# A change to a kernel

A Trainium2 kernel in raw Bass. Each change is traced through the code before it is run; then its result is given, and at the end why.

## The inputs

From the reference program:

~~~python
kernel_name = 'mk_vit_tower_d1_tok_img768_r4_e8acd8'
~~~

The reference program's inputs, by name, type and shape:

~~~text
x: float32 [64, 3, 224, 224]
L0_tok_freq_weight_h: float32 [16]
L0_tok_freq_weight_w: float32 [9]
L0_tok_proj_w: float32 [192, 432]
L0_tok_proj_b: float32 [192]
L0_tok_cls_token: float32 [1, 1, 192]
L0_tok_position_embeddings: float32 [1, 197, 192]
L0_attn_A_re: float32 [192, 64]
L0_attn_A_im: float32 [192, 64]
L0_attn_B_mat: float32 [192, 64]
L0_attn_C_mat: float32 [192, 64]
L0_attn_delta: float32 [192]
L0_ffn_router_w: float32 [192, 8]
L0_ffn_w_gate: float32 [8, 192, 192]
L0_ffn_w_up: float32 [8, 192, 192]
L0_ffn_w_down: float32 [8, 192, 192]
L0_ffn_ws_gate: float32 [192, 768]
L0_ffn_ws_up: float32 [192, 768]
L0_ffn_ws_down: float32 [768, 192]
L0_ffn_sg_w: float32 [192, 1]
L0_ffn_sg_b: float32 [1]
~~~

## The kernel

This version passes the check below. Parts that the changes do not touch are left out, as marked.

~~~python
from contextlib import ExitStack
import numpy as np
import concourse.bass as bass
from concourse import mybir
F32 = mybir.dt.float32
F16 = mybir.dt.float16
U32 = mybir.dt.uint32
ALU = mybir.AluOpType
ACT = mybir.ActivationFunctionType
B, C, IMG, P = 64, 3, 224, 16
SIDE = IMG // P
NPATCH = SIDE * SIDE
HALF = NPATCH // 2
SEQ = NPATCH + 1
D = 192
DH = D // 2
KH, KW = P, P // 2 + 1
NFREQ = KH * KW
FCH = NFREQ // 2
NST = 64
E, HE, HS = 8, 192, 768
EPS = 1e-5
SCALE = 16.0
GI = 4
# ... lines 25 to 32 stand in the diff
CG = 8
NCG = D // CG
TC = NPATCH
# ... lines 36 to 42 stand in the diff
LAST_NT = 3
NBLK = NTOK // BT + 1
# ... lines 45 to 72 left out
def pixel_fold():
# ... lines 74 to 81 left out
    first = [p for p, _ in pairs] + selfs[:2]
    second = [q for _, q in pairs] + selfs[:2]
    return first, second, len(pairs), selfs[2:]
def dft_constants():
    first, _, npairs, rest = pixel_fold()
    kh, kw = np.meshgrid(np.arange(KH), np.arange(KW), indexing="ij")
    kh, kw = kh.reshape(-1), kw.reshape(-1)
    def col(p):
        return np.cos(2 * np.pi * ((kh * p[0] + kw * p[1]) % P) / P) / P
# ... lines 91 to 108 stand in the diff
def pieces_of(region, shapes):
    views, at = [], 0
# ... lines 111 to 119 left out
    assert at <= region.shape[1]
    return views
# ... lines 122 to 128 stand in the diff
    queue.dma_start(tile[HALF:HALF + 1].rearrange("p q c t -> p (q c) t"),
                    bass.AP(taps.tensor, n * (CG * RW) + SKIP, [(RW * D, 1), (RW, CG), (1, TC)])).then_inc(landed, 16)
def embed(nc, io, u, area, taps, resid, mixed, consts, early_in, row_out, yc, spare, weights):
    with ExitStack() as ctx:
        def sb(name, shape, dt=F32):
            return ctx.enter_context(nc.sbuf_tensor(name, shape, dt))
        def sem(name):
            return ctx.enter_context(nc.semaphore(name))
        free = [u[:, k, b:b + B // 4].rearrange("p b d -> p (b d)") for k in range(2) for b in (B // 2, 3 * B // 4)]
        ssm, v, p, q, t1, t2, t4, t8, t14, ta, tb = pieces_of(
# ... lines 139 to 141 left out
        sr, si = pieces_of(free[2], ((2, KA // 2, DH),) * 2)
        zpd, = pieces_of(free[3], ((2, DH, KA),))
# ... lines 144 to 153 stand in the diff
        hc = sb("hc", [3, D])
        cst = sb("cst", [3, 6])
        cmv = sb("cmv", [3, 2])
        cve = sb("cve", [3, 1])
# ... lines 158 to 344 stand in the diff
            for c in range(C):
                for k in range(2):
                    nc.tensor.matmul(psw[:, c // 2, (c % 2) * D:(c % 2 + 1) * D], fa[0:FCH, k, :], pws[0:FCH, k, c, :],
# ... lines 348 to 352 left out
            last.then_inc(s["wps_ready"], 1)
            def tap_products(g, m):
                half, n = divmod((g - KG) * GI + m, NCG // 2)
                part = slice(half * NST, (half + 1) * NST)
                ch = slice(n * CG, (n + 1) * CG)
                for k in range(2):
                    last = nc.tensor.matmul(psk[g % 2][:, m], zpd[part, k, ch].rearrange("n d a -> n (d a)"),
                                            zqd[part, k, ch].rearrange("n d b -> n (d b)"),
# ... lines 361 to 389 stand in the diff
        def _(dve):
            n = [0]
# ... lines 392 to 407 left out
            def twice(o, t):
                nc.vector.tensor_scalar(p[:, 0], t[:, 0], 2.0, None, ALU.add)
                step(nc.vector.tensor_copy(p[:, 1], t[:, 1]))
                cmul(o, t, p)
# ... lines 412 to 424 left out
            def coefficients():
# ... lines 426 to 437 left out
                tt(q[:, 2], q[:, 3], q[:, 2], ALU.subtract)
                nc.vector.tensor_tensor(zp[:, 0, 0], q[:, 0], v[:, 0], ALU.mult)
                tt(zp[:, 1, 0], q[:, 2], v[:, 0], ALU.mult)
# ... lines 441 to 474 stand in the diff
                    dve.sem_inc(s["powers_ready"], 1)
            def fold(g):
                for c in range(C):
                    n = C * g + c
# ... lines 479 to 501 stand in the diff
                for n in range(2 * GI):
# ... lines 503 to 513 stand in the diff
            step(nc.vector.tensor_scalar(v, v, 1.0 / 16, None, ALU.mult))
            order = 8
            step(nc.vector.tensor_scalar(p, v, 1.0 / order, None, ALU.mult))
            step(nc.vector.tensor_scalar(p[:, 0], p[:, 0], 1.0, None, ALU.add))
            dve.wait_ge(s["loaded_w"], 64)
            step(nc.vector.scalar_tensor_tensor(out=fw[0:FCH], in0=freq[0:FCH, 0], scalar=SCALE, in1=freq[0:FCH, 1],
                                                op0=ALU.mult, op1=ALU.mult))
# ... lines 521 to 553 stand in the diff
                                           op0=ALU.mult, op1=ALU.mult).then_inc(s["yc_ready"], 1)
def store_mixed(queue, y, mixed, n, done, first, last):
    for q in range(2):
        rows = mixed[2 * n + q].rearrange("(b l) d -> b (l d)", l=SEQ)[first:last, DQ:SEQ * DQ]
        queue.dma_start(rows, y[q * B + first:q * B + last].rearrange("p l d -> p (l d)")).then_inc(done, 16)
def mix(nc, u, area, y_stored, taps, mixed, early_in, row_out, spare, block_stored, io, weights):
    with ExitStack() as ctx:
        def sb(name, shape, dt=F32):
            return ctx.enter_context(nc.sbuf_tensor(name, shape, dt))
        def sem(name):
            return ctx.enter_context(nc.semaphore(name))
# ... lines 565 to 570 left out
        ps = ctx.enter_context(nc.psum_tensor("conv", [128, 4, 512], F32))
        t_in = [sem(f"t_in{i}") for i in range(NTAP)]
        conv0, conv1, y0, y1 = (sem(n) for n in ("conv0", "conv1", "y0", "y1"))
        block = ctx.enter_context(nc.Block())
# ... lines 575 to 577 left out
        def _(sp):
# ... lines 579 to 624 left out
        def _(act):
            for n in range(NCG):
                if n == HG:
                    act.wait_ge(y0, HG)
                    act.wait_ge(y1, HG)
                    store_mixed(act, y[0], mixed, 0, block_stored, 0, FIRST_IMAGES)
                act.wait_ge(conv0, n + 1)
                nc.scalar.mul(out_view(n, 0), sums(n, 0), 1.0 / SCALE).then_inc(y0, 1)
            act.wait_ge(y0, NCG)
            act.wait_ge(y1, NCG)
            store_mixed(act, y[1], mixed, 1, block_stored, 0, BLOCK_IMAGES)
            store_mixed(act, y[1], mixed, 1, y_stored, BLOCK_IMAGES, FIRST_IMAGES)
        @block.vector
        def _(dve):
            for n in range(NCG):
                dve.wait_ge(conv1, n + 1)
                nc.vector.tensor_scalar(out_view(n, 1), sums(n, 1), 1.0 / SCALE, None, ALU.mult).then_inc(y1, 1)
# ... lines 642 to 645 left out
    at, width = weight_pieces()[n]
    queue.dma_start(weights["stage"][n % 2][:, 0:width], io["w_all"][:, at:at + width]).then_inc(weights["in"][n % 2], 16)
def load_constants(nc, io, ctx):
    def sb(name, shape, dt=F32):
        return ctx.enter_context(nc.sbuf_tensor(name, shape, dt))
    k = {"w_r": sb("wrf", [128, 2, E + 1]),
         "ident": sb("ident", [128, 128], F16),
         "tri": sb("tri", [128, 128], F16),
         "iota": sb("iota", [128, NT, E]),
         "sgb": sb("sgb", [128, NT, E + 1]),
         "ids": sb("ids", [128, (NBLK + 1) * NT], U32),
         "ctab": sb("ctab", [128, table_fields()[1]]),
# ... lines 658 to 684 left out
    at = n - (0, OWN, OWN + SPARE)[part]
    return t["sums"][part][:, at:at + nt]
def shared_expert(nc, io, t, spare, area, block_stored, y_stored, weights, resid, mixed, routed, out, consts):
    with ExitStack() as ctx:
        def sb(name, shape, dt=F32):
            return ctx.enter_context(nc.sbuf_tensor(name, shape, dt))
        def sem(name):
            return ctx.enter_context(nc.semaphore(name))
        w, ident = t["w"], t["ident"]
# ... lines 694 to 696 left out
        wrf, tri, ids, ctab = (consts[n] for n in ("w_r", "tri", "ids", "ctab"))
        ones = sb("ones", [128, 128], F16)
        fields, _ = table_fields()
# ... lines 700 to 703 left out
        iota, sgb = consts["iota"], consts["sgb"]
        mhalf = sb("mhalf2", [128, NT, 1])
        eps = sb("eps2", [128, NT, 1])
# ... lines 707 to 717 left out
        mv = sb("mv2", [128, NT, 2])
        ve = sb("ve2", [128, NT, 1])
        rs = sb("rs2", [128, NT, 1])
        nm = sb("nm2", [128, NT, 1])
        nb = sb("nb2", [128, NT, 1])
# ... lines 723 to 774 left out
        block = ctx.enter_context(nc.Block())
# ... lines 776 to 836 left out
        def _(pe):
# ... lines 838 to 866 left out
            def up(c):
# ... lines 868 to 870 left out
                for k, (ps, done) in enumerate(((psg, "g_ps"), (psu, "u_ps"))):
# ... lines 872 to 876 left out
                    last.then_inc(s[done], 1)
            def down(c):
                b, m = divmod(c, NSH)
                pe.wait_ge(s["hl_ready"], c + 1)
                for t in range(NT):
# ... lines 882 to 886 left out
                    for a, (hx, k) in enumerate(prods):
                        last = nc.tensor.matmul(o, hx[m % 2][:, ts], wd[k][:, m],
# ... lines 889 to 895 stand in the diff
            router(0, NT)
# ... lines 897 to 912 left out
            for c in (NSH * NOW - 2, NSH * NOW - 1):
# ... lines 914 to 920 stand in the diff
            def normal(b, nt):
                act.wait_ge(s["nb_ready"], b + 1)
# ... lines 923 to 927 left out
            def x_high(b, nt):
# ... lines 929 to 932 left out
                nc.scalar.copy(xs[b % NR][:, 0:nt, 0:D], xn[:, 0:nt]).then_inc(s["xhi_ready"], 1)
            def x_out(b, nt):
# ... lines 935 to 942 left out
                nc.scalar.copy(xt[b % XR][:, 2, 0:nt * 128], px16[1][:, 0:nt * 128]).then_inc(s["xt_a"], 1)
            def tanh(b, nt):
                act.wait_ge(s["route"], ROUTE * b + 3)
                nc.scalar.activation(th[:, 0:nt], z[:, 0:nt], ACT.Tanh, scale=0.5).then_inc(s["th_ready"], 1)
            def silu(c):
# ... lines 948 to 950 left out
                nc.scalar.activation(sg[c % 2][:], psg[:, c % 2], ACT.Silu, scale=1.0 / SCALE).then_inc(s["sg_ready"], 1)
# ... lines 952 to 985 left out
        def _(pool):
# ... lines 987 to 991 left out
            def rstd(b, nt):
                pool.wait_ge(s["mv_ready"], b + 1)
                nc.gpsimd.tensor_tensor(ve[:, 0:nt], mv[:, 0:nt, 1:2], eps[:, 0:nt], ALU.add).then_inc(s["ve_ready"], 1)
                pool.wait_ge(s["ve_ready"], b + 1)
                if b:
                    pool.wait_ge(s["xn_ready"], b)
                nc.gpsimd.tensor_tensor(rs[:, 0:nt], ve[:, 0:nt], mhalf[:, 0:nt], ALU.pow).then_inc(s["rs_ready"], 1)
                pool.wait_ge(s["rs_ready"], b + 1)
                pool.wait_ge(s["nm_ready"], b + 1)
                nc.gpsimd.tensor_tensor(nb[:, 0:nt], nm[:, 0:nt], rs[:, 0:nt], ALU.mult).then_inc(s["nb_ready"], 1)
# ... lines 1002 to 1007 left out
            def send(b, t):
                q = b % NR
                if t == 0:
# ... lines 1011 to 1013 left out
                    nc.gpsimd.tensor_tensor(carry[:], eps[:, 0], eps[:, 0], ALU.add).then_inc(s["carried"], 1)
# ... lines 1015 to 1039 left out
                tiles_sent = sum(tiles(b) for b in range(q, NBLK, NR))
                pool.wait_ge(s[f"sent{q}"], 32 * tiles_sent)
# ... lines 1042 to 1048 stand in the diff
                dve.wait_ge(s[f"rows_in{q}"], 40 * (b - q) + 80)
                if b * NT >= OWN:
# ... lines 1051 to 1057 left out
                last.then_inc(s["stats_ready"], 1)
                dve.wait_ge(s["memsets"], 4)
                dve.wait_ge(s["stats_ready"], b + 1)
                if b:
                    dve.wait_ge(s["nb_ready"], b)
                for i in range(nt):
                    last = nc.vector.bn_aggr(mv[:, i], st[:, i])
                last.then_inc(s["mv_ready"], 1)
                dve.wait_ge(s["mv_ready"], b + 1)
                nc.vector.tensor_scalar(nm[:, 0:nt], mv[:, 0:nt, 0:1], -1.0, None, ALU.mult).then_inc(s["nm_ready"], 1)
# ... lines 1068 to 1070 left out
            def logits(b, q, nt):
                dve.wait_ge(s["lg_ps"], b + 1)
                src = psx[:, 1, 256:256 + 16 * nt].rearrange("p (t e) -> p t e", e=16)[:, :, 0:E + 1]
# ... lines 1074 to 1079 left out
                nc.vector.tensor_tensor(z[:, 0:nt, 0:1], m8[:, 0:nt, 0:1], m8[:, 0:nt, 1:2],
                                        ALU.subtract).then_inc(s["route"], 1)
# ... lines 1082 to 1177 left out
            def low(c):
                dve.wait_ge(s["hh_ready"], c + 1)
                nc.vector.tensor_tensor(hl[c % 2][:], hf[c % 2][:], hh[c % 2][:],
                                        ALU.subtract).then_inc(s["hl_ready"], 1)
# ... lines 1182 to 1237 left out
        def sb(name, shape, dt=F32):
            return ctx.enter_context(nc.sbuf_tensor("unit_" + name, shape, dt))
        w, ident = t["w"], t["ident"]
# ... lines 1241 to 1269 left out
        block = ctx.enter_context(nc.Block())
# ... lines 1271 to 1286 left out
        def _(sp):
            n = pairs(nc.sync)
            def load(i, q):
                wait(sp, "xt_ps", 2 * (i - 1))
                wait(sp, "words_ready", i - 1)
                at = table(nc.sync, 0, i)
                sp.dma_start(xu[q][:], routed[bass.ds(at, UNIT)].rearrange("(t p) d -> p t d", p=128)
                             ).then_inc(s[f"x_in{q}"], 16)
            schedule(n, sp, load)
            load(2 * n, 0)
# ... lines 1297 to 1465 left out
def finish(nc, t, weights, parts, out):
    with ExitStack() as ctx:
        def sb(name, shape, dt=F32):
            return ctx.enter_context(nc.sbuf_tensor("end_" + name, shape, dt))
# ... lines 1470 to 1486 left out
        block = ctx.enter_context(nc.Block())
# ... lines 1488 to 1496 left out
            def store(b):
                sp.wait_ge(all_added, b + 1)
                sums, lo = sums_of(t, b, tiles(b)), 0
                if b == NBLK - 1:
                    old = (NBLK - 1) * BT - LAST_START
                    sp.dma_start(out[LAST_START + old:LAST_START + 128], sums[old:128, 0]).then_inc(stored, 16)
                    lo, sums = 1, sums[:, 1:]
                    n[0] += 1
                rows = out[start(b) + lo * 128:start(b) + tiles(b) * 128].rearrange("(t p) d -> p t d", p=128)
                sp.dma_start(rows, sums).then_inc(stored, 16)
                n[0] += 1
# ... lines 1508 to 1550 left out
        def _(act):
            for c in range(CHUNKS + 1):
                if c < CHUNKS:
                    n = place(c)[2] * 128
                    act.wait_ge(g_ps, c + 1)
                    if c >= 2:
                        act.wait_ge(hf_ready, c - 1)
                    nc.scalar.activation(sg[c % 2][:, 0:n], psg[:, c % 2, 0:n], ACT.Silu,
                                         scale=1.0 / SCALE).then_inc(sg_ready, 1)
                if c >= 1:
                    n = place(c - 1)[2] * 128
                    act.wait_ge(hf_ready, c)
                    if c >= 3:
                        act.wait_ge(down_ps, c - 2)
                    nc.scalar.copy(hh[(c - 1) % 2][:, 0:n], hf[(c - 1) % 2][:, 0:n]).then_inc(hh_ready, 1)
        @block.gpsimd
        def _(pool):
            for b in range(NBLK):
                i, nt = b % RING, tiles(b)
                pool.wait_ge(y_in[i], 32 * (b // RING + 1))
                nc.gpsimd.tensor_tensor(y[i][:, 0, 0:nt], y[i][:, 0, 0:nt], y[i][:, 1, 0:nt],
                                        ALU.add).then_inc(pair_added, 1)
        @block.vector
        def _(dve):
# ... lines 1575 to 1582 left out
            def low(c):
                i, n = c % 2, place(c)[2] * 128
                dve.wait_ge(hh_ready, c + 1)
                nc.vector.tensor_tensor(hl[i][:, 0:n], hf[i][:, 0:n], hh[i][:, 0:n],
                                        ALU.subtract).then_inc(hl_ready, 1)
# ... lines 1588 to 1603 left out
            done = 0
# ... lines 1605 to 1617 left out
def build(nc, io, out):
    taps = nc.dram_tensor("taps", (D, RW), F32, kind="Internal").ap()
    resid = nc.dram_tensor("resid", (NTOK, D), F32, kind="Internal").ap()
    mixed = nc.dram_tensor("mixed", (4, NTOK, DQ), F32, kind="Internal").ap()
    routed = nc.dram_tensor("routed", (XROWS, RX // 2), U32, kind="Internal").ap()
    parts = nc.dram_tensor("parts", (2 * NTOK, D), F32, kind="Internal").ap()
    with ExitStack() as outer:
        y_stored = outer.enter_context(nc.semaphore("y_stored"))
        area = outer.enter_context(nc.sbuf_tensor("area", [128, AREA], F32))
        spare = outer.enter_context(nc.sbuf_tensor("spare", [128, NPATCH * DQ], F32))
        consts = load_constants(nc, io, outer)
        weights = {"stage": [outer.enter_context(nc.sbuf_tensor(f"stage{i}", [128, W_EXPERT], F32)) for i in range(2)],
                   "in": [outer.enter_context(nc.semaphore(f"stage_in{i}")) for i in range(2)]}
        block_stored = outer.enter_context(nc.semaphore("block_stored"))
        row_out = outer.enter_context(nc.semaphore("row_out"))
        early_in = [outer.enter_context(nc.semaphore(f"early_in{i}")) for i in range(NEARLY)]
        with ExitStack() as ctx:
            u = ctx.enter_context(nc.sbuf_tensor("u", [128, 2, B, D], F32))
            yc = ctx.enter_context(nc.sbuf_tensor("yc", [1, D], F32))
            embed(nc, io, u, area, taps, resid, mixed, consts, early_in, row_out, yc, spare, weights)
            mix(nc, u, area, y_stored, taps, mixed, early_in, row_out, spare, block_stored, io, weights)
# ... lines 1639 to 1648 stand in the diff
    return {"fa": fa, "fx": fx, "signs": signs, "iota": np.ascontiguousarray(iota),
            "ids": np.concatenate(ids, 1).astype(np.uint32), "ctab": table_constants(),
            "ident": np.eye(128, dtype=np.float16), "tri": np.triu(np.ones((128, 128)), 1).astype(np.float16)}
# ... lines 1652 to 1654 left out
    fields, at = {}, 0
# ... lines 1656 to 1670 left out
    for name, (at, width) in fields.items():
        t[:, at:at + width] = values[name]
    return t
def layout(inputs):
    g = {k.replace("L0_", ""): np.asarray(v) for k, v in inputs.items()}
    first, second, _, rest = pixel_fold()
    x = g["x"].reshape(B, C, SIDE, P, SIDE, P).transpose(1, 3, 5, 0, 2, 4).reshape(C, P * P, NG, GT)
    def pick(pix):
        return x[:, [r * P + s for r, s in pix]]
# ... lines 1680 to 1686 stand in the diff
    ww = np.tile(g["tok_freq_weight_w"], KH).reshape(2, FCH)
    a["freq"] = np.stack([wh, ww]).transpose(2, 0, 1)
    pos = g["tok_position_embeddings"][0]
    bias = np.broadcast_to(g["tok_proj_b"], (HALF, 2, D))
# ... lines 1691 to 1709 left out
    sgb = np.zeros((128, NT, E + 1), np.float32)
# ... lines 1711 to 1714 left out
def kernel(**inputs):
# ... lines 1716 to 1719 left out
    arrays, io = {}, {}
    for name, a in layout(inputs).items():
        arrays[f"in_{name}_dram"] = a
        io[name] = nc.dram_tensor(f"in_{name}_dram", a.shape, _mybir.dt.from_np(a.dtype), kind="ExternalInput").ap()
# ... lines 1724 to 1727 left out
~~~

## The check

Each version is built for the chip and then run in the instruction-level simulator with its race detector on. The run must end, and the outputs must be finite and agree with the reference within bounds. A version can fail by a data race, a semaphore race, a deadlock, NaN or inf, wrong values, a read of memory that it has not written, or a refusal by the build. The simulator fills memory that was never written with NaN and refuses most reads of bytes that still belong to an earlier tile.

## Change 1, to the kernel above

~~~diff
--- before.py
+++ after.py
@@ -25,8 +25,9 @@
 NG = B // GI
 GT = GI * NPATCH
 ROWS = 128
-NX = 18
-NSLOT = 6
+NX = 6
+NSLOT = 9
+NH = 3
 QG, RQ = 4, 32
 KA, KB = 15, 14
 KL = KA * KB
@@ -36,7 +37,7 @@
 DQ = DH // 2
 SKIP = KL - SEQ
 RW = SKIP + 1 + HALF + TC
-AREA = max(2 * NSLOT * GT, NPATCH * DQ)
+AREA = max(12 * GT, NPATCH * DQ)
 NEARLY = AREA // (CG * TC)
 NTOK = B * SEQ
 BT, NT = 512, 4
@@ -91,18 +92,18 @@
     fa = np.stack([col(p) * (1.0 if n < npairs else 0.5) for n, p in enumerate(first)], 1)
     fx = np.zeros((NFREQ, C, ROWS))
     for c in range(C):
-        for rep in range(3):
-            for k, p in enumerate(rest):
-                for j in range(QG):
-                    fx[:, c, RQ * j + rep * 6 + c * 2 + k] = col(p)
+        for k, p in enumerate(rest):
+            for j in range(QG):
+                fx[:, c, RQ * j + c * 2 + k] = col(p)
     fa = fa.reshape(2, FCH, ROWS).transpose(1, 0, 2)
     fx = fx.reshape(2, FCH, C, ROWS).transpose(1, 0, 2, 3)
     return np.ascontiguousarray(fa, np.float32), np.ascontiguousarray(fx, np.float32)
-def pixel_slots(area):
-    at = [area[:, n * GT:(n + 1) * GT] for n in range(2 * NSLOT)]
+def pixel_slots(area, spare):
+    held = AREA // GT
+    at = [area[:, n * GT:(n + 1) * GT] for n in range(held)]
+    at += [spare[:, n * GT:(n + 1) * GT] for n in range(2 * NSLOT - held)]
     return at[0::2], at[1::2]
-def load_pixels(sp, io, x_in, area, g, c):
-    xa, xb = pixel_slots(area)
+def load_pixels(sp, io, x_in, xa, xb, g, c):
     n = C * g + c
     for dst, src in ((xa, "xa"), (xb, "xb")):
         sp.dma_start(dst[n % NSLOT], io[src][g, :, c]).then_inc(x_in[n % NSLOT], 16)
@@ -122,7 +123,7 @@
 def toeplitz_slots(area):
     size = CG * TC
     return [area[0:HALF + 1, i * size:(i + 1) * size].rearrange("p (q c t) -> p q c t", q=2, c=CG // 2)
-            for i in range(NEARLY)]
+            for i in [*range(NEARLY // 2, NEARLY), *range(NEARLY // 2)]]
 def load_toeplitz(queue, taps, tile, n, landed):
     queue.dma_start(tile[0:HALF].rearrange("p q c t -> p (q c) t"),
                     bass.AP(taps.tensor, n * (CG * RW) + SKIP + 1, [(1, HALF), (RW, CG), (1, TC)])).then_inc(landed, 16)
@@ -144,10 +145,10 @@
         zp = zpd.rearrange("p k d a -> p k a d")[:, :, ::-1]
         fa, pw, pws, freq, fw = pieces_of(free[3], ((2, ROWS), (2, C, D), (2, C, D), (2, 2), (2,)))
         fx, = pieces_of(free[2], ((2, C, ROWS),))
-        w_hi = sb("w_hi", [ROWS, C + 1, D], F16)
-        w_lo = sb("w_lo", [ROWS, C, D], F16)
-        w_x = sb("w_x", [ROWS, D], F16)
-        signs = sb("signs", [ROWS, 2])
+        w32 = sb("w32", [ROWS, C + 1, D])
+        w_of = sb("w_of", [ROWS, QG, D])
+        ident = sb("ident32", [HALF, HALF])
+        signs = sb("signs", [ROWS, QG])
         kf = sb("kf", [CG * KA, NCG, CG * KB])
         zero = sb("zero", [DH, RW - KL])
         cl = sb("cl", [3, 2, D])
@@ -158,187 +159,174 @@
         crs = sb("crs", [3, 1])
         uc = sb("uc", [3, D])
         k0 = sb("k0", [1, D])
-        xa, xb = pixel_slots(area)
+        xa, xb = pixel_slots(area, spare)
         xe = [x[:, 0:GT] for x in weights["stage"]]
-        half = spare[:, 0:4 * C * GT // 2 + 4 * GT // 2].bitcast(F16)
-        xh = [half[:, i * C * GT:(i + 1) * C * GT].rearrange("p (c t) -> p c t", c=C) for i in range(2)]
-        xl = [half[:, i * C * GT:(i + 1) * C * GT].rearrange("p (c t) -> p c t", c=C) for i in (2, 3)]
-        eh = [half[:, (4 * C + i) * GT:(4 * C + i + 1) * GT] for i in range(2)]
-        es = [half[:, (4 * C + i) * GT:(4 * C + i + 1) * GT] for i in (2, 3)]
         add = sb("add", [HALF, 2, D])
         pos = sb("pos", [HALF, 2, D])
-        at = 4 * C * GT // 2 + 4 * GT // 2
+        at = 2 * NSLOT * GT - AREA
         size = GI * 2 * D
         h = [spare[0:HALF, at + i * size:at + (i + 1) * size].rearrange("p (m k d) -> p m k d", m=GI, k=2)
-             for i in range(2)]
+             for i in range(NH)]
         st = sb("st", [HALF, GI * 2, 6])
-        mv = [sb(f"mv{i}", [HALF, GI * 2, 2]) for i in range(2)]
+        mv = [sb(f"e_mv{i}", [HALF, GI * 2, 2]) for i in range(NH)]
         mhalf = sb("mhalf", [HALF, GI * 2, 1])
-        eps = sb("eps", [HALF, GI * 2, 1])
-        none = sb("none", [HALF, GI * 2, 1])
-        ve = sb("ve", [HALF, GI * 2, 1])
-        mr = sb("mr", [HALF, GI * 2, 1])
-        rs = [sb(f"rs{i}", [HALF, GI * 2, 1]) for i in range(2)]
-        nb = [sb(f"nb{i}", [HALF, GI * 2, 1]) for i in range(2)]
+        ve = [sb(f"e_ve{i}", [HALF, GI * 2, 1]) for i in range(NH)]
+        nm = [sb(f"e_nm{i}", [HALF, GI * 2, 1]) for i in range(NH)]
+        rs = [sb(f"e_rs{i}", [HALF, GI * 2, 1]) for i in range(NH)]
+        nb = [sb(f"e_nb{i}", [HALF, GI * 2, 1]) for i in range(NH)]
         ps = ctx.enter_context(nc.psum_tensor("ps", [128, 2 * GI, 512], F32))
         psw = ps[:, GI:GI + 2, 0:2 * D]
         psk = [ps[0:CG * KA, i * GI:(i + 1) * GI, 2 * D:2 * D + CG * KB] for i in range(2)]
-        names = ("loaded_w", "loaded_a", "loaded_c", "pos_in", "pws_ready", "wps_ready", "whi_ready", "w_ready",
+        names = ("loaded_w", "loaded_a", "loaded_c", "pos_in", "pws_ready", "wps_ready", "w_ready", "add_ready",
                  "cmv_ready", "cve_ready", "uc_ready", "vector_done", "powers_ready",
-                 "kf_ready", "zero_ready", "taps_out", "k0_in", "yc_ready", "out_done",
-                 "folded", "xh_ready", "xl_ready", "eh_ready", "es_ready", "tokens_ready",
-                 "h_ready", "stats_ready", "mv_ready", "ve_ready", "rs_ready", "mr_ready", "nb_ready", "const_ready",
-                 "u_ready", "h_out0", "h_out1")
+                 "kf_ready", "zero_ready", "taps_out", "taps_rest", "k0_in", "yc_ready", "out_done",
+                 "folded", "tokens_ready", "h_ready", "stats_ready", "mv_ready", "ve_ready", "rs_ready", "nb_ready",
+                 "const_ready", "u_ready", "h_out0", "h_out1", "h_out2")
         s = {name: sem(name) for name in names}
         x_in = [sem(f"x_in{i}") for i in range(NSLOT)]
         e_in = [sem(f"e_in{i}") for i in range(2)]
-        KG, NK = 5, NCG // GI
+        KG, NK = 8, NCG // GI
         block = ctx.enter_context(nc.Block())
         @block.sync
         def _(sp):
             def load_rest(m):
                 sp.dma_start(xe[m % 2][:], io["xe"][m]).then_inc(e_in[m % 2], 16)
-            def taps_rows():
+            def taps_rows(first, last, done):
+                sp.wait_ge(s["kf_ready"], -(-last // GI))
                 for i in range(CG):
-                    dst = bass.AP(taps.tensor, i * RW, [(KB, KA), (CG * RW, NCG), (1, KB)])
-                    sp.dma_start(dst, kf[i * KA:(i + 1) * KA, :, i * KB:(i + 1) * KB]).then_inc(s["taps_out"], 16)
+                    dst = bass.AP(taps.tensor, (first * CG + i) * RW, [(KB, KA), (CG * RW, last - first), (1, KB)])
+                    sp.dma_start(dst, kf[i * KA:(i + 1) * KA, first:last, i * KB:(i + 1) * KB]).then_inc(s[done], 16)
+            for dst, src in ((freq, "freq"), (pw, "pw"), (fa, "fa"), (fx, "fx")):
+                sp.dma_start(dst[0:FCH], io[src][:]).then_inc(s["loaded_w"], 16)
+            for n in range(C):
+                load_pixels(sp, io, x_in, xa, xb, 0, n)
+            load_rest(0)
+            for n in range(C, NSLOT):
+                load_pixels(sp, io, x_in, xa, xb, n // C, n % C)
+            load_rest(1)
+            sp.wait_ge(s["zero_ready"], 1)
+            for n in range(2):
+                sp.dma_start(taps[n * DH:(n + 1) * DH, KL:RW], zero[:]).then_inc(s["taps_out"], 16)
+            ready = -(-NEARLY // GI) * GI
+            for g in range(NG):
+                if g % QG == 0 and g >= 2 * QG:
+                    sp.wait_ge(s["tokens_ready"], GI * QG * (g // QG - 1))
+                    load_rest(g // QG)
+                if g == KG + NK:
+                    taps_rows(0, ready, "taps_out")
+                for c in range(C):
+                    n = C * g + c
+                    if n >= NSLOT:
+                        if c == 0:
+                            sp.wait_ge(s["tokens_ready"], GI * (g - NSLOT // C + 1))
+                        sp.wait_ge(s["folded"], n - NSLOT + 1)
+                        load_pixels(sp, io, x_in, xa, xb, g, c)
+            taps_rows(ready, NCG, "taps_rest")
+            sp.wait_ge(s["tokens_ready"], GI * (KG + NK))
+            sp.wait_ge(s["uc_ready"], 1)
+            sp.dma_start(u[HALF:HALF + 1, 0], uc[0:1].unsqueeze(1).to_broadcast([1, B, D])).then_inc(s["out_done"], 16)
+            sp.dma_start(resid.rearrange("(b l) d -> l b d", l=SEQ)[0:1],
+                         hc[0:1, :].unsqueeze(1).to_broadcast([1, B, D])).then_inc(s["out_done"], 16)
+            sp.wait_ge(s["taps_out"], 16 * (2 + CG))
+            for n, tile in enumerate(toeplitz_slots(area)):
+                if n == NEARLY // 2:
+                    sp.wait_ge(s["tokens_ready"], GI * NG)
+                load_toeplitz(sp, taps, tile, n, early_in[n])
+            sp.wait_ge(s["out_done"], 16 * 2)
+        @block.scalar
+        def _(act):
+            act.dma_start(ssm, io["ssm"][:]).then_inc(s["loaded_a"], 16)
+            act.dma_start(cl[:], io["cls"][:]).then_inc(s["loaded_c"], 16)
+            act.dma_start(signs[:], io["signs"][:]).then_inc(s["loaded_c"], 16)
+            act.dma_start(consts["ident"][:], io["ident"][:]).then_inc(s["loaded_c"], 16)
+            act.dma_start(add[:], io["pos"][0]).then_inc(s["pos_in"], 16)
+            act.dma_start(pos[:], io["pos"][1]).then_inc(s["pos_in"], 16)
             def taps_first():
                 with nc.allow_non_contiguous_dma(reason="one tap of each channel"):
                     for n in range(2):
                         for q in range(2):
                             rows = taps[n * DH:(n + 1) * DH, KL - 1].rearrange("(g q c) -> q g c", q=2, c=CG // 2)
                             dst = k0[:, n * DH + q * DQ:n * DH + (q + 1) * DQ]
-                            sp.dma_start(dst.rearrange("p (g c) -> p g c", c=CG // 2),
+                            act.dma_start(dst.rearrange("p (g c) -> p g c", c=CG // 2),
                                          rows[q:q + 1]).then_inc(s["k0_in"], 16)
-            for dst, src in ((freq, "freq"), (pw, "pw"), (fa, "fa"), (fx, "fx")):
-                sp.dma_start(dst[0:FCH], io[src][:]).then_inc(s["loaded_w"], 16)
-            for n in range(C):
-                load_pixels(sp, io, x_in, area, 0, n)
-            load_rest(0)
-            for n in range(C, NSLOT):
-                load_pixels(sp, io, x_in, area, n // C, n % C)
-            load_rest(1)
-            sp.wait_ge(s["zero_ready"], 1)
-            for n in range(2):
-                sp.dma_start(taps[n * DH:(n + 1) * DH, KL:RW], zero[:]).then_inc(s["taps_out"], 16)
-            for g in range(NG):
-                if g % QG == 0 and g >= 2 * QG:
-                    sp.wait_ge(s["es_ready"], g // QG - 1)
-                    load_rest(g // QG)
-                for c in range(C):
-                    n = C * g + c
-                    if n >= NSLOT:
-                        sp.wait_ge(s["xl_ready"], n - NSLOT + 1)
-                        load_pixels(sp, io, x_in, area, g, c)
-            sp.wait_ge(s["kf_ready"], NK)
-            taps_rows()
-            sp.wait_ge(s["uc_ready"], 1)
-            sp.dma_start(u[HALF:HALF + 1, 0], uc[0:1].unsqueeze(1).to_broadcast([1, B, D])).then_inc(s["out_done"], 16)
-            sp.dma_start(resid.rearrange("(b l) d -> l b d", l=SEQ)[0:1],
-                         hc[0:1, :].unsqueeze(1).to_broadcast([1, B, D])).then_inc(s["out_done"], 16)
-            sp.wait_ge(s["taps_out"], 16 * (2 + CG))
-            taps_first()
-            sp.wait_ge(s["xl_ready"], C * NG)
-            for n, tile in enumerate(toeplitz_slots(area)):
-                load_toeplitz(sp, taps, tile, n, early_in[n])
-            sp.wait_ge(s["yc_ready"], 1)
-            for c in range(4):
-                sp.dma_start(mixed[c].rearrange("(b l) d -> l b d", l=SEQ)[0:1],
-                             yc[0:1, c * DQ:(c + 1) * DQ].unsqueeze(1).to_broadcast([1, B, DQ])
-                             ).then_inc(row_out, 16)
-            sp.wait_ge(s["out_done"], 16 * 2)
-        @block.scalar
-        def _(act):
-            act.dma_start(ssm, io["ssm"][:]).then_inc(s["loaded_a"], 16)
-            act.dma_start(cl[:], io["cls"][:]).then_inc(s["loaded_c"], 16)
-            act.dma_start(signs[:], io["signs"][:]).then_inc(s["loaded_c"], 16)
-            act.dma_start(add[:], io["pos"][0]).then_inc(s["pos_in"], 16)
-            act.dma_start(pos[:], io["pos"][1]).then_inc(s["pos_in"], 16)
-            def split(g):
-                for c in range(C):
-                    n = C * g + c
-                    act.wait_ge(s["folded"], n + 1)
-                    if g >= 2 and c == 0:
-                        act.wait_ge(s["tokens_ready"], GI * (g - 1))
-                    nc.scalar.copy(xh[g % 2][:, c], xa[n % NSLOT][:]).then_inc(s["xh_ready"], 1)
-            def rest_high(m):
-                act.wait_ge(e_in[m % 2], 16 * (m // 2 + 1))
-                nc.scalar.copy(eh[m % 2][:], xe[m % 2][:]).then_inc(s["eh_ready"], 1)
+            def evict(g):
+                i = g % NH
+                if g >= NH:
+                    act.wait_ge(s[f"h_out{i}"], 32 * (g // NH))
+                    act.wait_ge(s["u_ready"], g - NH + 1)
+                    act.wait_ge(s["stats_ready"], g - NH + 1)
+                for m in range(GI):
+                    act.wait_ge(s["tokens_ready"], GI * g + m + 1)
+                    nc.scalar.mul(h[i][:, m].rearrange("p k d -> p (k d)"), ps[0:HALF, GI * (g % 2) + m, 0:2 * D],
+                                  1.0 / SCALE).then_inc(s["h_ready"], 1)
             def store(g):
                 act.wait_ge(s["h_ready"], GI * (g + 1))
                 rows = resid.rearrange("(b l) d -> b l d", l=SEQ)[GI * g:GI * (g + 1), 1:SEQ]
                 for k in range(2):
                     act.dma_start(rows[:, k * HALF:(k + 1) * HALF].rearrange("b l d -> l b d"),
-                                  h[g % 2][:, :, k]).then_inc(s[f"h_out{g % 2}"], 16)
+                                  h[g % NH][:, :, k]).then_inc(s[f"h_out{g % NH}"], 16)
             def normal(g):
                 act.wait_ge(s["nb_ready"], g + 1)
                 if g == NG // 2:
                     act.wait_ge(s["powers_ready"], 1)
                 if g == 3 * NG // 4:
                     act.wait_ge(s["tokens_ready"], GI * (KG + NK))
-                for n in range(2 * GI):
-                    last = nc.scalar.activation(u[0:HALF, n % 2, GI * g + n // 2], h[g % 2][:, n // 2, n % 2],
-                                                ACT.Identity, bias=nb[g % 2][:, n], scale=rs[g % 2][:, n])
+                for n in range(2 * GI if g < NG - 1 else GI):
+                    last = nc.scalar.activation(u[0:HALF, n % 2, GI * g + n // 2], h[g % NH][:, n // 2, n % 2],
+                                                ACT.Identity, bias=nb[g % NH][:, n], scale=rs[g % NH][:, n])
                 last.then_inc(s["u_ready"], 1)
             def taps_out_of(r):
-                act.wait_ge(s["h_ready"], GI * (KG + r + 1))
                 nc.scalar.copy(kf[:, r * GI:(r + 1) * GI], psk[(KG + r) % 2]).then_inc(s["kf_ready"], 1)
+            act.wait_ge(s["loaded_c"], 48)
+            nc.scalar.copy(ident[:], consts["ident"][0:HALF, 0:HALF])
             act.wait_ge(s["wps_ready"], 1)
-            nc.scalar.copy(w_hi[:].rearrange("p (i c) e -> p i (c e)", i=2), psw).then_inc(s["whi_ready"], 1)
+            nc.scalar.copy(w32[:].rearrange("p (i c) e -> p i (c e)", i=2), psw).then_inc(s["w_ready"], 1)
+            act.wait_ge(s["w_ready"], 1)
+            for j in range(QG):
+                last = nc.scalar.mul(w_of[:, j], w32[:, C], signs[:, j:j + 1])
+            last.then_inc(s["w_ready"], 1)
             for step in range(NG + 3):
-                if step < NG and step % QG == 0:
-                    rest_high(step // QG)
-                if step < NG:
-                    split(step)
-                if 0 <= step - 2 < NG:
-                    store(step - 2)
                 if 0 <= step - 3 < NG:
                     normal(step - 3)
-                if 0 <= step - 2 - KG < NK:
-                    taps_out_of(step - 2 - KG)
+                if 0 <= step - 1 < NG:
+                    evict(step - 1)
+                if 0 <= step - 1 - KG < NK:
+                    taps_out_of(step - 1 - KG)
+                if 0 <= step - 2 < NG - 1:
+                    store(step - 2)
+                if step == NG:
+                    store(NG - 1)
+                    act.wait_ge(s["taps_rest"], 16 * CG)
+                    taps_first()
                 if step >= NG:
-                    for name in (("w_r", "ident", "tri"), ("iota", "sgb"), ("ids", "ctab"))[step - NG]:
+                    for name in (("w_r", "tri"), ("iota", "sgb"), ("ids", "ctab"))[step - NG]:
                         act.dma_start(consts[name][:], io[name][:]).then_inc(consts["in"], 16)
-            for i in range(2):
-                act.wait_ge(s[f"h_out{i}"], 16 * NG)
+            act.wait_ge(s["yc_ready"], 1)
+            for c in range(4):
+                act.dma_start(mixed[c].rearrange("(b l) d -> l b d", l=SEQ)[0:1],
+                              yc[0:1, c * DQ:(c + 1) * DQ].unsqueeze(1).to_broadcast([1, B, DQ])
+                              ).then_inc(row_out, 16)
+            for i in range(NH):
+                act.wait_ge(s[f"h_out{i}"], 32 * len(range(i, NG, NH)))
         @block.gpsimd
         def _(pool):
-            def low(g):
-                for c in range(C):
-                    n = C * g + c
-                    pool.wait_ge(s["xh_ready"], n + 1)
-                    nc.gpsimd.tensor_tensor(xl[g % 2][:, c], xa[n % NSLOT][:], xh[g % 2][:, c],
-                                            ALU.subtract).then_inc(s["xl_ready"], 1)
             def rstd(g):
-                i = g % 2
-                pool.wait_ge(s["mv_ready"], g + 1)
-                if g >= 1:
-                    pool.wait_ge(s["rs_ready"], g)
-                nc.gpsimd.tensor_tensor(ve[:], mv[i][:, :, 1:2], eps[:], ALU.add).then_inc(s["ve_ready"], 1)
+                i = g % NH
                 pool.wait_ge(s["ve_ready"], g + 1)
-                if g >= 2:
-                    pool.wait_ge(s["u_ready"], g - 1)
-                nc.gpsimd.tensor_tensor(rs[i][:], ve[:], mhalf[:], ALU.pow).then_inc(s["rs_ready"], 1)
+                if g >= NH:
+                    pool.wait_ge(s["u_ready"], g - NH + 1)
+                nc.gpsimd.tensor_tensor(rs[i][:], ve[i][:], mhalf[:], ALU.pow).then_inc(s["rs_ready"], 1)
                 pool.wait_ge(s["rs_ready"], g + 1)
-                if g >= 1:
-                    pool.wait_ge(s["nb_ready"], g)
-                nc.gpsimd.tensor_tensor(mr[:], mv[i][:, :, 0:1], rs[i][:], ALU.mult).then_inc(s["mr_ready"], 1)
-                pool.wait_ge(s["mr_ready"], g + 1)
-                nc.gpsimd.tensor_tensor(nb[i][:], none[:], mr[:], ALU.subtract).then_inc(s["nb_ready"], 1)
+                nc.gpsimd.tensor_tensor(nb[i][:], nm[i][:], rs[i][:], ALU.mult).then_inc(s["nb_ready"], 1)
             nc.gpsimd.memset(zero[:], 0.0).then_inc(s["zero_ready"], 1)
             nc.gpsimd.memset(mhalf[:], -0.5).then_inc(s["const_ready"], 1)
-            nc.gpsimd.memset(eps[:], EPS).then_inc(s["const_ready"], 1)
-            nc.gpsimd.memset(none[:], 0.0).then_inc(s["const_ready"], 1)
-            pool.wait_ge(s["const_ready"], 3)
+            pool.wait_ge(s["const_ready"], 1)
             pool.wait_ge(s["cmv_ready"], 1)
             nc.gpsimd.tensor_scalar(cve[:], cmv[:, 1:2], EPS, None, ALU.add).then_inc(s["cve_ready"], 1)
             pool.wait_ge(s["cve_ready"], 1)
             nc.gpsimd.tensor_tensor(crs[:], cve[:], mhalf[0:3, 0], ALU.pow).then_inc(s["cve_ready"], 1)
-            for step in range(NG + 3):
-                if 0 <= step - 3 < NG:
-                    rstd(step - 3)
-                if step < NG:
-                    low(step)
+            for g in range(NG):
+                rstd(g)
         @block.tensor
         def _(pe):
             pe.wait_ge(s["pws_ready"], 1)
@@ -361,29 +349,32 @@
                                             start=(k == 0), stop=(k == 1))
                 return last
             for g in range(NG):
-                i, j = g % 2, g % QG
-                p = slice(RQ * j, RQ * j + NX)
+                i, j, e = g % 2, g % QG, g // QG
                 if g == 0:
-                    pe.wait_ge(s["w_ready"], 1)
-                pe.wait_ge(s["xl_ready"], C * g + C)
-                pe.wait_ge(s["es_ready"], g // QG + 1)
+                    pe.wait_ge(s["w_ready"], 2)
+                    pe.wait_ge(s["add_ready"], 1)
+                if j == 0:
+                    pe.wait_ge(e_in[e % 2], 16 * (e // 2 + 1))
+                pe.wait_ge(s["folded"], C * g + C)
                 for m in range(GI):
                     bank = GI * i + m
                     if g >= 2:
                         pe.wait_ge(s["h_ready"], GI * (g - 2) + m + 1)
                     if m == 0 and KG <= g - 2 < KG + NK:
                         pe.wait_ge(s["kf_ready"], g - 1 - KG)
-                    if m == 0 and g == KG:
-                        pe.wait_ge(s["powers_ready"], 1)
+                    nc.tensor.matmul(ps[0:HALF, bank, 0:2 * D], ident[:], add[:].rearrange("p k d -> p (k d)"),
+                                     start=True, stop=False, skip_group_check=True)
                     for k in range(2):
                         out = ps[0:HALF, bank, k * D:(k + 1) * D]
                         t = slice((2 * m + k) * HALF, (2 * m + k + 1) * HALF)
                         for c in range(C):
-                            nc.tensor.matmul(out, xh[i][:, c, t], w_hi[:, c], start=(c == 0), stop=False)
-                            nc.tensor.matmul(out, xh[i][:, c, t], w_lo[:, c], start=False, stop=False)
-                            nc.tensor.matmul(out, xl[i][:, c, t], w_hi[:, c], start=False, stop=False)
-                        last = nc.tensor.matmul(out, es[g // QG % 2][p, t], w_x[p], start=False, stop=True)
+                            nc.tensor.matmul(out, xa[(C * g + c) % NSLOT][:, t], w32[:, c], start=False, stop=False,
+                                             skip_group_check=True)
+                        last = nc.tensor.matmul(out, xe[e % 2][:, t], w_of[:, j], start=False, stop=True,
+                                                skip_group_check=True)
                     if KG <= g < KG + NK:
+                        if m == 0 and g == KG:
+                            pe.wait_ge(s["powers_ready"], 1)
                         last = tap_products(g, m)
                     last.then_inc(s["tokens_ready"], 1)
         @block.vector
@@ -441,34 +432,39 @@
             def chain(at):
                 if at == 0:
                     cmul(t1, v, p)
-                    for _ in range(4):
+                    for _ in range(2):
+                        twice(t1, t1)
+                if at == 1:
+                    for _ in range(2):
                         twice(t1, t1)
                     coefficients()
-                if at == 1:
+                if at == 2:
                     twice(t2, t1)
                     twice(t4, t2)
                     twice(t8, t4)
+                if at == 3:
                     both(ta, t8, t4)
                     both(t14, ta, t2)
                     step(nc.vector.tensor_scalar(t14[:, 1], t14[:, 1], -1.0, None, ALU.mult))
-                if at == 2:
                     nc.vector.memset(zq[:, 0, 0], 1.0)
                     nc.vector.memset(zq[:, 1, 0], 0.0)
                     for m, t in ((1, t1), (2, t2), (4, t4), (8, t8)):
                         power(zq, m, t)
+                if at == 4:
                     raised(zq, 3, zq[:, :, 2], 1, 1)
                     raised(zq, 5, zq[:, :, 4], 1, 3)
                     raised(zq, 9, zq[:, :, 8], 1, 5)
-                if at == 3:
+                if at == 5:
                     power(tb.unsqueeze(2), 0, t14)
                     raised(zp, 1, tb, 0, 1)
                     twice(t1, t14)
                     power(tb.unsqueeze(2), 0, t1)
                     raised(zp, 2, tb, 0, 2)
+                if at == 6:
                     twice(t2, t1)
                     power(tb.unsqueeze(2), 0, t2)
                     raised(zp, 4, tb, 0, 4)
-                if at == 4:
+                if at == 7:
                     twice(t4, t2)
                     power(tb.unsqueeze(2), 0, t4)
                     raised(zp, 8, tb, 0, 7)
@@ -479,23 +475,8 @@
                     dve.wait_ge(x_in[n % NSLOT], 32 * (n // NSLOT + 1))
                     nc.vector.tensor_tensor(xa[n % NSLOT][:], xa[n % NSLOT][:], xb[n % NSLOT][:],
                                             ALU.add).then_inc(s["folded"], 1)
-            def low_rows(m):
-                dve.wait_ge(s["eh_ready"], m + 1)
-                if m >= 2:
-                    dve.wait_ge(s["tokens_ready"], GI * QG * (m - 1))
-                nc.vector.scalar_tensor_tensor(out=es[m % 2][:], in0=eh[m % 2][:], scalar=signs[:, 1:2],
-                                               in1=xe[m % 2][:], op0=ALU.mult, op1=ALU.add).then_inc(s["es_ready"], 1)
             def finish(g):
-                i = g % 2
-                if g >= 2:
-                    dve.wait_ge(s[f"h_out{i}"], 32 * (g // 2))
-                    dve.wait_ge(s["u_ready"], g - 1)
-                for m in range(GI):
-                    dve.wait_ge(s["tokens_ready"], GI * g + m + 1)
-                    nc.vector.scalar_tensor_tensor(
-                        out=h[i][:, m].rearrange("p k d -> p (k d)"), in0=ps[0:HALF, GI * i + m, 0:2 * D],
-                        scalar=1.0 / SCALE, in1=add[:].rearrange("p k d -> p (k d)"),
-                        op0=ALU.mult, op1=ALU.add).then_inc(s["h_ready"], 1)
+                i = g % NH
                 dve.wait_ge(s["h_ready"], GI * (g + 1))
                 if g >= 1:
                     dve.wait_ge(s["mv_ready"], g)
@@ -503,11 +484,14 @@
                     last = nc.vector.bn_stats(st[:, n], h[i][:, n // 2, n % 2])
                 last.then_inc(s["stats_ready"], 1)
                 dve.wait_ge(s["stats_ready"], g + 1)
-                if g >= 2:
-                    dve.wait_ge(s["nb_ready"], g - 1)
+                if g >= NH:
+                    dve.wait_ge(s["nb_ready"], g - NH + 1)
                 for n in range(2 * GI):
                     last = nc.vector.bn_aggr(mv[i][:, n], st[:, n])
                 last.then_inc(s["mv_ready"], 1)
+                dve.wait_ge(s["mv_ready"], g + 1)
+                nc.vector.tensor_scalar(nm[i][:], mv[i][:, :, 0:1], -1.0, None, ALU.mult)
+                nc.vector.tensor_scalar(ve[i][:], mv[i][:, :, 1:2], EPS, None, ALU.add).then_inc(s["ve_ready"], 1)
             dve.wait_ge(s["loaded_a"], 16)
             tt(v[:, 0], are, dl, ALU.mult)
             tt(v[:, 1], aim, dl, ALU.mult)
@@ -521,33 +505,33 @@
             nc.vector.tensor_tensor(pws[0:FCH], pw[0:FCH],
                                     fw[0:FCH].unsqueeze(2).unsqueeze(3).to_broadcast([FCH, 2, C, D]),
                                     ALU.mult).then_inc(s["pws_ready"], 1)
-            dve.wait_ge(s["loaded_c"], 32)
+            dve.wait_ge(s["loaded_c"], 48)
             tt(hc[:], cl[:, 0], cl[:, 1], ALU.add)
             step(nc.vector.bn_stats(cst[:], hc[:]))
             nc.vector.bn_aggr(cmv[:], cst[:]).then_inc(s["cmv_ready"], 1)
             dve.wait_ge(s["pos_in"], 32)
             tt(add[:], add[:], pos[:], ALU.add)
+            nc.vector.tensor_scalar(add[:], add[:], SCALE, None, ALU.mult).then_inc(s["add_ready"], 1)
             for k in range(order - 1, 4, -1):
                 taylor(k)
-            dve.wait_ge(s["whi_ready"], 1)
-            nc.vector.tensor_tensor(w_lo[:, 0:2].rearrange("p c e -> p (c e)"), psw[:, 0],
-                                    w_hi[:, 0:2].rearrange("p c e -> p (c e)"), ALU.subtract)
-            nc.vector.tensor_tensor(w_lo[:, 2], psw[:, 1, 0:D], w_hi[:, 2], ALU.subtract)
-            nc.vector.scalar_tensor_tensor(out=w_x[:], in0=w_hi[:, C], scalar=signs[:, 0:1], in1=psw[:, 1, D:2 * D],
-                                           op0=ALU.mult, op1=ALU.add).then_inc(s["w_ready"], 1)
+            fold(0)
             for k in range(4, 1, -1):
                 taylor(k)
             dve.wait_ge(s["cve_ready"], 2)
             nc.vector.tensor_scalar(uc[:], hc[:], cmv[:, 0:1], crs[:], ALU.subtract, ALU.mult
                                     ).then_inc(s["uc_ready"], 1)
             for at in range(NG + 2):
-                if at < NG:
+                if 0 < at < NG:
                     fold(at)
-                    if at % QG == 0:
-                        low_rows(at // QG)
+                chain(at)
                 if 0 <= at - 2:
                     finish(at - 2)
-                chain(at)
+            g = NG - 1
+            dve.wait_ge(s["nb_ready"], NG)
+            for n in range(GI, 2 * GI):
+                last = nc.vector.tensor_scalar(u[0:HALF, n % 2, GI * g + n // 2], h[g % NH][:, n // 2, n % 2],
+                                               rs[g % NH][:, n], nb[g % NH][:, n], ALU.mult, ALU.add)
+            last.then_inc(s["u_ready"], 1)
             dve.wait_ge(s["k0_in"], 64)
             dve.wait_ge(s["uc_ready"], 1)
             nc.vector.scalar_tensor_tensor(out=yc[:], in0=k0[:], scalar=1.0 / SCALE, in1=uc[0:1, :],
@@ -889,7 +873,7 @@
                                                 start=(a == 0 and m == 0 and t % 2 == 0),
                                                 stop=(a == 2 and m == NSH - 1), skip_group_check=True)
                 last.then_inc(s["down"], 1)
-            pe.wait_ge(consts["in"], 112)
+            pe.wait_ge(consts["in"], 96)
             pe.wait_ge(s["wr_ready"], 1)
             pe.wait_ge(s["memsets"], 4)
             transposes(0, NT)
@@ -914,7 +898,7 @@
                 down(c)
         @block.scalar
         def _(act):
-            act.wait_ge(consts["in"], 112)
+            act.wait_ge(consts["in"], 96)
             nc.scalar.mul(wrf[:], wrf[:], SCALE).then_inc(s["wrf_hi"], 1)
             act.wait_ge(s["wrf_hi"], 1)
             nc.scalar.copy(wr[0][:], wrf[:]).then_inc(s["wrf_hi"], 1)
@@ -1042,7 +1026,7 @@
         @block.vector
         def _(dve):
             dve.wait_ge(s["memsets"], 4)
-            dve.wait_ge(consts["in"], 112)
+            dve.wait_ge(consts["in"], 96)
             dve.wait_ge(s["wrf_hi"], 2)
             nc.vector.tensor_tensor(wr[1][:], wrf[:], wr[0][:], ALU.subtract).then_inc(s["wr_ready"], 1)
             def add(b, q, nt):
@@ -1639,10 +1623,9 @@
         feed_forward(nc, io, spare, area, block_stored, y_stored, weights, resid, mixed, routed, parts, out, consts)
 def constants():
     fa, fx = dft_constants()
-    signs = np.zeros((ROWS, 2), np.float32)
+    signs = np.zeros((ROWS, QG), np.float32)
     for j in range(QG):
-        signs[RQ * j + 6:RQ * j + 12, 0] = -1.0
-        signs[RQ * j + 12:RQ * j + 18, 1] = -1.0
+        signs[RQ * j:RQ * j + NX, j] = 1.0
     iota = np.broadcast_to(np.arange(E, dtype=np.float32), (128, NT, E))
     slot = np.arange(NT)[None] * 128 + np.arange(128)[:, None]
     ids = [b * BT + slot for b in range(NBLK - 1)] + [LAST_START + slot, NOWHERE + 0 * slot]
@@ -1680,7 +1663,7 @@
     a = {"xa": pick(first).transpose(2, 1, 0, 3), "xb": pick(second).transpose(2, 1, 0, 3)}
     rest = pick(rest).transpose(2, 0, 1, 3).reshape(NG, 2 * C, GT)
     a["xe"] = np.zeros((NG // QG, QG, RQ, GT), np.float32)
-    a["xe"][:, :, 0:NX] = np.tile(rest, (1, 3, 1)).reshape(NG // QG, QG, NX, GT)
+    a["xe"][:, :, 0:NX] = rest.reshape(NG // QG, QG, NX, GT)
     a["xe"] = a["xe"].reshape(NG // QG, ROWS, GT)
     a["pw"] = g["tok_proj_w"].T.reshape(C, 2, FCH, D).transpose(2, 1, 0, 3)
     wh = np.repeat(g["tok_freq_weight_h"], KW).reshape(2, FCH)
~~~

### Trace

1. Hunks in order.
 - Constants: `NX` 18→6, `NSLOT` 6→9, `NH = 3`; `AREA` now uses 12*GT.
 - `fx` loses its three repeats. `pixel_slots` spills into `spare`. `toeplitz_slots` is reordered.
 - embed buffers: fp32 `w32`, `w_of`, `ident32`; triple `h`, `e_mv`, `e_ve`, `e_nm`, `e_rs`, `e_nb`. Semaphores `whi_ready`, `xh/xl/eh/es_ready` go; `add_ready`, `taps_rest`, `h_out2` come. `KG` 5→8.
 - sync: `taps_rows` split in two, new waits, `taps_first` and the `mixed` row moved away.
 - scalar: `evict`, `store` by NH, last `normal` halved, `taps_first`.
 - gpsimd: `low` gone, shorter `rstd`.
 - tensor: identity matmul adds `add`, fp32 products, `powers_ready` wait moved.
 - vector: chain split into eight parts, `finish` without eviction, the `whi_ready` wait and w_lo/w_x block removed, the last half-group normalised here.
 - Later: `consts["in"]` 112→96, `signs` masks, `xe` layout.

2. Slots. GT = 784, so AREA = max(9408, 9408) = 9408 and held = 12. Six slots go to `spare`, 4704 columns. `at` = 14112-9408 = 4704; three `h` of 1536 end at 9312, within 9408. `at[0::2]` gives xa[0..5] in area and xa[6..8] in spare.

3. Pixel reuse. Group g uses slots 3*(g%3)+c. For g = 3 the load waits tokens_ready >= 4 (group 0 done) and folded >= 1, 2, 3. For g = 9 it waits 28; for g = 15, 52, i.e. groups 0..12, and group 12 held slots 0..2. `xe`: at g = 8 the wait is 16, groups 0..3, which read xe[0]; at g = 12 it is 32. Closed by `sp.wait_ge(s["tokens_ready"], GI * (g - NSLOT // C + 1))`.

4. Early Toeplitz tiles. Tiles 0..2 sit at area columns 4704..9407, pixel slots 3..5, last used by group 13; the earlier wait is GI*14 = 56. Tiles 3..5 overlie slots 0..2, used by group 15; the wait is 64. Tiles 0..5 need taps of channel groups 0..5; `ready` = 8, and taps_out >= 160 covers two zero fills and eight row DMAs. These reads are ordered.

5. PSUM. The identity matmul has start=True over 384 columns; the four later products per half accumulate on set bits. Taps lie in columns 384..495 of the same bank and start after the tokens are complete, so clearing bits there harms nothing. Banks are reused after `h_ready` and `kf_ready`. `psw` (banks 4, 5) is read by ScalarE only, and PE waits w_ready 2 before the loop. `add` is scaled by 16 and divided by SCALE at eviction, so values agree.

6. Eviction ring. evict(3) waits h_out0 >= 32, u_ready >= 1, stats_ready >= 1. Store(0) was issued at step 2, normal(0) at step 3, before evict(3) at step 4. evict(15) at step 16 waits h_out0 >= 160, from five earlier stores in slot 0. The end count is 32*6 for slot 0 and 32*5 for the others. No cycle appears: DVE at = 8 wants tokens of group 6, while PE wants powers only at group 8, posted by chain(7).

7. u_ready has two incrementers. DVE's increment follows nb_ready 16, and rstd(15) already passed u_ready >= 13, the largest printed wait. evict(15) passed too, since h_ready precedes it. No wait is met wrongly.

8. Removed wait. The old vector code had `dve.wait_ge(s["whi_ready"], 1)` before any chain. ScalarE posted it after wps_ready, that is, after PE had read `fa`, `pws`, `fx`. Which writes did that guard? `zpd` takes 2*96*14 = 2688 columns of free[3] from 0; `fa` takes 0..255, `pw` 256..1407, `pws` 1408..2559 of the same free[3]. `zp[:, 0, 0]` is zpd's a = 13: columns 13, 27, ..., 1343, through `fa`; `zp[:, 1, 0]` gives 1357 to 2687, through `pws`. PE reads rows 0..71 of both; zp covers those rows.

9. Is the write still ordered after those matmuls? After `pws_ready`, DVE waits loaded_c, pos_in, x_in in fold(0), cve_ready (ScalarE is not involved: Pool, from DVE's own cmv), then chain(0), then fold(1) on x_in slots 3..5, which sync loads without any token wait. chain(1) then calls `coefficients()`, whose printed end is `nc.vector.tensor_tensor(zp[:, 0, 0], q[:, 0], v[:, 0], ALU.mult)`. The first printed DVE wait depending on PE is `h_ready` in finish(0), at = 2. So these writes are unordered with the reads by `nc.tensor.matmul(psw[...], fa[0:FCH, k, :], pws[...])`. The opening lines of `coefficients` are left out, so a wait there cannot be excluded; the printed passing code did not need one. The Trainium skill, in its architecture page, states that engines synchronise only through semaphores, so elapsed time is no order.

10. `taps_first`, moved to ScalarE. It reads column KL-1 of taps for all 192 channels, after `act.wait_ge(s["taps_rest"], 16 * CG)`. Channels 0..63 are written by `taps_rows(0, ready, "taps_out")`, whose semaphore ScalarE never waits for. Sync waits taps_out only after issuing taps_rest, and posts nothing to ScalarE from that wait. The Trainium skill's DMA page says the issuing queue does not order completions and that the completion semaphore is the ordering; its strongly ordered increments might cover equal-shaped DMAs on the same engines, since both splits lead with 14. By semaphores alone this DRAM read is also unordered with the write. Before the change, sync waited `taps_out` first.

11. Remaining places. consts: six DMAs after the identity moved, 6*16 = 96. `ve`/`nm` reuse is closed by nb_ready >= g-2. DVE's final writes touch b = 62, 63, disjoint from ScalarE's n < 4 (b = 60, 61), and zpd is dead by then. `ident` is copied before the w_ready increments on ScalarE.

12. Weighing. Slots, counts, banks and values hold. The `zp` writes over `fa`/`pws`, met first, at at = 1, lost their ordering; so perhaps did the first-tap read of `taps`, near the end, if the strongly ordered increments of step 10 do not cover it. Either should be reported as a data race unless an unseen line or, for the `taps` read, those increments order it. The forecast is a failure by data race.

Verdict before the run: it fails with a data race (chance of passing: 13 in 100).

### Result

The version failed with a data race.

~~~text
RaceCondition: Single-core race (core 0)
WRITE(u) without proper synchronization with prior op READ(u) which is PE instruction #7, but this WRITE is only synchronized with PE instructions through #0.
Prior Instruction I-744 :  PE Matmult out=[dt.float32@ps_set+2752:[[4096, 128], [1, 192]]] in=[dt.float32@u_set+22912:[[24576, 72], [1, 192]], dt.float32@u_set+18432:[[24576, 72], [1, 128]]] start_tensor_calc=True stop_tensor_calc=False tile_size=(128, 128) tile_position=(0, 0) 
Current Instruction I-1620 : DVE TensorTensor wait:S[vector_done]>=53 out=[dt.float32@u_set+21518:[[24576, 128], [15, 96]]] in=[dt.float32@u_set+7008:[[24576, 128], [1, 96]], dt.float32@u_set+6624:[[24576, 128], [1, 96]]] op=AluOpType.mult 
~~~

## Trying a fix

Steps 8 and 9 found it: the DVE write steps by 15, so it covers columns 14 to 1439 of `free[3]`, reaching `pws` from 1408 (22912 in `u`), which PE #7 reads. DVE needs `wps_ready` first. Step 10's `taps_first` is given the full `taps_out` count too, in case `taps_rest` does not cover those writes.

~~~diff
--- before.py
+++ after.py
@@ -297,4 +297,5 @@
                 if step == NG:
                     store(NG - 1)
+                    act.wait_ge(s["taps_out"], 16 * (2 + CG))
                     act.wait_ge(s["taps_rest"], 16 * CG)
                     taps_first()
@@ -516,4 +517,5 @@
                 taylor(k)
             fold(0)
+            dve.wait_ge(s["wps_ready"], 1)
             for k in range(4, 1, -1):
                 taylor(k)
~~~

`wps_ready` follows the set-up matmuls, so all later DVE writes over `fa`, `pws` and `fx` come after PE's reads. PE reaches it from `pws_ready`, already posted, so no cycle forms. The `taps_out` total is two fills plus eight row DMAs, 160, all issued before `taps_rest`; sync waits for nothing from ScalarE's last steps. No space changes. A fault in left-out lines remains the main risk, and a pass is likelier than not. Chance of passing: 80 in 100.

The patched version passed the check.

The run confirms that the patch clears the reported race; the patched version was not run on a chip. The `wps_ready` wait cures the fault and keeps the whole change. It stands earlier than the `zp` writes need: the last Taylor steps, `chain(0)` and `fold(1)` now also come after the set-up matmuls, as the DVE steps after the old `whi_ready` wait did. The need for the `taps_out` wait is not proven: the strongly ordered increments of `taps_rest` may already cover those writes. No other place to mend shows.

## Why change 1 failed

The deciding rule, from the Trainium skill's architecture page, is that engines synchronise only through semaphores. Before the change, `dve.wait_ge(s["whi_ready"], 1)` ordered the `zp` writes after PE's reads, because ScalarE posted it after `wps_ready`. One wait on the last set-up matmul is enough, since matmuls complete in program order by the TensorE page. On a chip a late matmul could therefore take overwritten weights; not run.

The trace in hindsight. Steps 8 and 9 decided it, by the true cause.

Step 8, "2*96*14 = 2688 columns": `KA` is 15, so 2880. "a = 13: columns 13, 27, ..., 1343" is really a = 14: 14, 29, ..., 1439, which also meets `pws`. "1357 to 2687" is 1454 to 2879.

Step 10, "both splits lead with 14": the leading count is `KA` = 15.

Step 12, "Either should be reported": the failing run named only the `zp` write, and the patched version orders both.

Step 9 left the hidden opening of `coefficients` open; the message settles that no wait there helped.

To carry over. When a removed block takes a cross-engine wait with it, list every later access, on that engine and on any that relied on it for order, that conflicts with what the other engine, or an engine that it had waited for, did before its signal: a write over what was read or written, a read of what was written, or, in PSUM, any access to the same bank and quadrant, reads included. Include aliased views of one buffer, and find the semaphore that now orders each.
